# A change to a kernel

A Trainium2 kernel in raw Bass. Each change is traced through the code before it is run; then its result is given, and at the end why.

## The inputs

From the reference program:

~~~python
kernel_name = 'mk_seq_postln_d1_jaxref_r8_8416f4'
_drawn_inputs = setup_inputs
def setup_inputs(seed: int=0):
    np.random.seed(seed)
    _w = jnp.asarray
    def _L0_attn_setup():
        import jax, jax.numpy as jnp
        import numpy as np
        INFTY_APPROX = 1e+30
        ROTARY_BASE = 10000.0
        D_HEAD = 128
        def rope(x, base=ROTARY_BASE):
            *_, length, width = x.shape
            half = width // 2
            positions = jnp.arange(length)[:, None].astype(jnp.float32)
            ang_freqs = jnp.power(base, -jnp.arange(half) / half)[None, :]
            radians = positions * ang_freqs
            cos = jnp.cos(radians).astype(x.dtype)[None, None]
            sin = jnp.sin(radians).astype(x.dtype)[None, None]
            even, odd = jnp.split(x, 2, axis=-1)
            return jnp.concatenate([even * cos - odd * sin, even * sin + odd * cos], axis=-1)
        key = jax.random.key(seed)
        ks = jax.random.split(key, 5)
        B, T, M, H, D = (2, 256, 128, 8, D_HEAD)
        x = jax.random.normal(ks[0], (B, T, M), dtype=jnp.float32)
        scale = M ** (-0.5)
        wq = jax.random.normal(ks[1], (M, H, D), dtype=jnp.float32) * scale
        wk = jax.random.normal(ks[2], (M, H, D), dtype=jnp.float32) * scale
        wv = jax.random.normal(ks[3], (M, H, D), dtype=jnp.float32) * scale
        wo = jax.random.normal(ks[4], (H, D, M), dtype=jnp.float32) * scale
        return {'x': x, 'wq': wq, 'wk': wk, 'wv': wv, 'wo': wo}
    _L0_attn_in = _L0_attn_setup()
    def _L0_ffn_setup():
        import jax, jax.numpy as jnp
        import numpy as np
        EPS = 1e-12
        def rms_norm(t, gamma):
            n = jnp.maximum(jnp.linalg.norm(t, axis=-1, keepdims=True), EPS)
            scale = jnp.sqrt(jnp.asarray(t.shape[-1], t.dtype))
            return t / n * scale * gamma
        key = jax.random.key(seed)
        ks = jax.random.split(key, 4)
        b, s, d = (4, 512, 128)
        e, t = (8, 64)
        hidden = 4 * d
        return {'x': jax.random.normal(ks[0], (b, s, d), dtype=jnp.float32), 'gamma_x': jnp.ones((d,), dtype=jnp.float32), 'gamma_slot': jnp.ones((d,), dtype=jnp.float32), 'slot_embeds': jax.random.normal(ks[1], (e, t, d), dtype=jnp.float32), 'w1': jax.random.normal(ks[2], (d, hidden), dtype=jnp.float32) * (1.0 / np.sqrt(d)), 'w2': jax.random.normal(ks[3], (hidden, d), dtype=jnp.float32) * (1.0 / np.sqrt(hidden))}
    _L0_ffn_in = _L0_ffn_setup()
    _d = {'L0_attn_x': _L0_attn_in['x'], 'L0_attn_wq': _L0_attn_in['wq'], 'L0_attn_wk': _L0_attn_in['wk'], 'L0_attn_wv': _L0_attn_in['wv'], 'L0_attn_wo': _L0_attn_in['wo'], 'L0_ffn_gamma_x': _L0_ffn_in['gamma_x'], 'L0_ffn_gamma_slot': _L0_ffn_in['gamma_slot'], 'L0_ffn_slot_embeds': _L0_ffn_in['slot_embeds'], 'L0_ffn_w1': _L0_ffn_in['w1'], 'L0_ffn_w2': _L0_ffn_in['w2']}
    _x0 = _d['L0_attn_x']
    _d['L0_attn_x'] = jax.random.normal(jax.random.fold_in(jax.random.key(seed), 1), (8, 1024, 128), dtype=_x0.dtype)
    del _x0
    return _d
def setup_inputs(seed=0):
    import zlib
    import numpy as np
    out = dict(_drawn_inputs(seed))
    spreads = {'L0_ffn_gamma_x': (1.0, 0.2), 'L0_ffn_gamma_slot': (1.0, 0.2)}
    factors = {}
    for name, (base, spread) in spreads.items():
        noise = np.random.default_rng([zlib.crc32(name.encode()), seed]).standard_normal(out[name].shape)
        drawn = base * np.exp(spread * noise) if base else spread * noise
        out[name] = jnp.asarray(drawn.astype(out[name].dtype))
    for name, factor in factors.items():
        out[name] = (out[name] * factor).astype(out[name].dtype)
    return out
~~~

## The kernel

This version passes the check below. Parts that the changes do not touch are left out, as marked.

~~~python
from contextlib import ExitStack
import numpy as np
import concourse.bass as bass
from concourse import mybir
P = 128
BANK = 512
ALU = mybir.AluOpType
ACT = mybir.ActivationFunctionType
AX = mybir.AxisListType
F32 = mybir.dt.float32
F32R = mybir.dt.float32r
BF16 = mybir.dt.bfloat16
# ... lines 13 to 19 left out
    def sb(self, name, shape, dt):
        return self.ctx.enter_context(self.nc.sbuf_tensor(name, shape, dt))
    def ps(self, name, shape):
        return self.ctx.enter_context(self.nc.psum_tensor(name, shape, F32))
    def sem(self, name):
        return self.ctx.enter_context(self.nc.semaphore(name))
def matmul_split(pe, out, stat_hi, stat_lo, mov_hi, mov_lo, start, stop):
    pe.matmul(out, stat_hi, mov_hi, start=start, stop=False, skip_group_check=True)
    pe.matmul(out, stat_hi, mov_lo, start=False, stop=False, skip_group_check=True)
    return pe.matmul(out, stat_lo, mov_hi, start=False, stop=stop, skip_group_check=True)
def wait_apart(eng, sem, value, ticks):
    eng.wait_ge(sem, value)
    eng.sem_inc(ticks, 1)
def f32(ap):
    return ap.bitcast(F32)
# ... lines 35 to 42 left out
def prepare_block(nc, x, wq, wk, wv, wo, rope_c, rope_s, kept):
    B, T, M = x.shape
    H = wq.shape[1]
    NT = T // P
    with ExitStack() as ctx:
# ... lines 48 to 75 left out
        def _(act):
# ... lines 77 to 80 left out
            act.activation(kept.x_whole[:, :], ps_x[:, :], ACT.Copy).then_inc(x_copied, 1)
            act.wait_ge(x_copied, 1)
            act.activation(kept.x_t[:, 0, :], kept.x_whole[:, :], ACT.Copy).then_inc(x_hi, 1)
            act.wait_ge(wv_turned, 1)
            act.activation(wv_t[:, :, :], ps_w[:, 0, :].rearrange("p (h m) -> p h m", h=H),
                           ACT.Copy).then_inc(wv_copied, 1)
            act.wait_ge(wvo_made, 1)
            act.activation(kept.wvo[:, :, :], ps_w[:, 1, :].rearrange("p (h m) -> p h m", h=H),
                           ACT.Copy).then_inc(wvo_copied, 1)
        @block.vector
        def _(dve):
            for i, (hi, lo, scale) in enumerate(((WQ_HI, WQ_LO, 1.0 / P), (WK_HI, WK_LO, 1.0))):
                dve.wait_ge(w_landed[i], 16)
                raw = w_raw[:, i, :].rearrange("p (h d) -> p h d", h=H)
                dve.tensor_scalar(kept.w[:, :, hi, :], raw, scale, None, ALU.mult).then_inc(qk_split, 1)
                dve.wait_ge(qk_split, 2 * i + 1)
                dve.scalar_tensor_tensor(kept.w[:, :, lo, :], raw, scale, f32(kept.w[:, :, hi, :]),
                                         ALU.mult, ALU.subtract).then_inc(qk_split, 1)
                if i == 0:
                    dve.wait_ge(x_hi, 1)
                    dve.tensor_tensor(kept.x_t[:, 1, :], kept.x_whole[:, :], f32(kept.x_t[:, 0, :]),
                                      ALU.subtract).then_inc(x_lo, 1)
# ... lines 103 to 119 left out
def rope_tables(T, D):
    half = D // 2
# ... lines 122 to 139 left out
def attention_block(nc, x, kept, y_t, B, H, T):
    NT = T // P
    D = P
# ... lines 143 to 150 left out
    PARTS = ((1, slice(0, T)), (0, slice(6 * P, T)), (0, slice(0, 6 * P)))
    with ExitStack() as ctx:
# ... lines 153 to 168 left out
        neg_max = s.sb("neg_max", [P, 2, NT], F32)
# ... lines 170 to 175 left out
        ps_slot = s.ps("ps_slot", [P, 2, T])
        ps_turn = s.ps("ps_turn", [P, 2, BANK])
        ps_y = s.ps("ps_y", [P, 2, BANK])
# ... lines 179 to 184 left out
        turned = s.sem("turned")
        v_half = s.sem("v_half")
        pv_done = s.sem("pv_done")
        maxed = s.sem("maxed")
# ... lines 189 to 192 left out
        turn_lo = s.sem("turn_lo")
# ... lines 194 to 196 left out
        exped = s.sem("exped")
# ... lines 198 to 203 left out
        def turn_views(bank_no, par, part=0):
            at = 0
            bank = (bank_no + par * NB_TURN) % 2
            for t, j0, j1 in TURN_BANKS[bank_no][1]:
                c = (t % 4) * P
                src = ps_turn[:, bank, at:at + (j1 - j0) * P].rearrange("p (j c) -> p j c", c=P)
                if t < 4:
                    yield pt_low[:, part, j0:j1, c:c + P], src
                elif j0 == 0:
                    yield pt_split[:, part, :, c:c + P], src
# ... lines 214 to 218 left out
        def _(sp):
# ... lines 220 to 228 left out
            def swap(which, raw_count):
                sp.wait_ge(qk_raw, raw_count)
                for half in range(2):
                    sp.dma_start(swapped[which][64 * half:64 * half + 64, :],
                                 unrot[which][64 - 64 * half:128 - 64 * half, :]).then_inc(swap_landed[which], 16)
            sp.sem_inc(w_landed[0], 32)
# ... lines 235 to 240 left out
            def head(b, head_no, par, next_w, new_x):
# ... lines 242 to 246 left out
                else:
                    sp.sem_inc(x_landed[par], 32)
                swap(0, head_no * 2 + 3)
                swap(1, head_no * 2 + 4)
            def batch(b, more):
# ... lines 252 to 259 left out
                else:
                    sp.sem_inc(x_rows_landed, 16)
                sp.wait_ge(y_copied, b + 2)
                sp.dma_start(y_t[b, :, :], y_out[:, :]).then_inc(y_free, 16)
            with sp.Fori(0, B - 2) as b:
                batch(b, True)
            for b in range(B - 2, B):
                batch(b, False)
            sp.wait_ge(y_free, 16 * B + 1)
            for par in range(2):
                sp.wait_ge(w_landed[par], 32 * (B * H // 2 + 1))
                sp.wait_ge(x_landed[par], 32 * (B * H // 2 + 1))
        @block.gpsimd
        def _(pool):
# ... lines 274 to 284 left out
            def mul_cos_k(count):
                wait_apart(pool, qk_raw, count * 2, ticks)
                pool.tensor_tensor(rot[1][:, :], unrot[1][:, :], kept.rope[:, 0, :], ALU.mult).then_inc(cos_made[1], 1)
            def mul_sin(which, count):
                wait_apart(pool, swap_landed[which], count * 32, ticks)
                pool.tensor_tensor(swapped[which][:, :], swapped[which][:, :], kept.rope[:, 1, :],
                                   ALU.mult).then_inc(sin_made[which], 1)
            def norm(head_no, par, slot_no):
                wait_apart(pool, inverted, head_no * 6 + slot_no + 1, ticks)
                for t in SLOT_TILES[slot_no]:
                    tile = probs[:, p_at[t]:p_at[t] + width[t]]
                    pool.tensor_scalar(tile, tile, inv[:, par, stat_col[t]:stat_col[t] + 1], 1.0,
                                       ALU.mult, ALU.mult).then_inc(normed, 1)
# ... lines 298 to 312 left out
            with pool.Fori(0, B) as b:
                wait_apart(pool, x_hi, b + 1, ticks)
                pool.tensor_tensor(kept.x_t[:, 1, :], kept.x_whole[:, :], f32(kept.x_t[:, 0, :]),
                                   ALU.subtract).then_inc(x_lo, 1)
# ... lines 317 to 320 left out
        def _(act):
            def exp(head_no, par, slot_no):
                for i, t in enumerate(SLOT_TILES[slot_no]):
                    c = stat_col[t]
                    act.wait_ge(maxed, head_no * NT + c + 1)
                    src = slot(SCORE_FILLS[slot_no], par)[:, i * BANK:i * BANK + width[t]]
                    last = act.activation(probs[:, p_at[t]:p_at[t] + width[t]], src, ACT.Exp,
                                          bias=neg_max[:, par, c:c + 1], accum_out=sums[:, par, c:c + 1])
                last.then_inc(exped, 1)
            def raw(which, fill_no, fill, par):
                act.wait_ge(filled, fill_no)
                act.activation(unrot[which][:, :], slot(fill, par), ACT.Copy).then_inc(qk_raw, 1)
            def split_hi(part, par, count):
                act.wait_ge(rotated[part], count)
                which, cols = PARTS[part]
                act.activation(qk[par][which][:, 0, cols], rot[which][:, cols], ACT.Copy).then_inc(hi_made[part], 1)
            def split_v_hi(count, fill, par, v_par):
                act.wait_ge(v_half, count)
                act.activation(v_low[v_par][:, 0, :], slot(fill, par)[:, 0:BANK], ACT.Copy).then_inc(v_hi, 1)
            def copy_turn(head_no, par, bank_no):
                act.wait_ge(turned, head_no * NB_TURN + bank_no + 1)
                for dst, src in turn_views(bank_no, par):
                    last = act.activation(dst, src, ACT.Copy)
                last.then_inc(turn_copied, 1)
            act.sem_inc(turn_copied, 2)
            act.sem_inc(y_copied, 1)
# ... lines 347 to 354 left out
            def head(head_no, par):
                nxt = 1 - par
                for part in (K_ALL, Q_FIRST, Q_REST):
                    act.wait_ge(lo_made[part], head_no + 1)
                raw(0, head_no * FILLS + F_Q, F_Q, par)
                raw(1, head_no * FILLS + F_K, F_K, par)
# ... lines 361 to 370 stand in the diff
                copy_turn(head_no, par, 7)
                exp(head_no, par, 4)
                split_hi(K_ALL, nxt, head_no + 2)
                exp(head_no, par, 5)
                copy_turn(head_no, par, 8)
                split_hi(Q_FIRST, nxt, head_no + 2)
                copy_turn(head_no, par, 9)
                copy_turn(head_no, par, 10)
# ... lines 379 to 381 left out
            with act.Fori(0, B) as b:
# ... lines 383 to 385 left out
                for half in range(2):
                    act.activation(kept.x_whole[:, half * BANK:(half + 1) * BANK], ps_turn[:, half, :],
                                   ACT.Copy).then_inc(x_copied, 1)
                act.wait_ge(x_copied, b * 2 + 2)
                act.activation(kept.x_t[:, 0, :], kept.x_whole[:, :], ACT.Copy).then_inc(x_hi, 1)
# ... lines 391 to 395 left out
                act.activation(y_out[:, :].rearrange("p (g c) -> p g c", g=2), ps_y[:, :, :],
                               ACT.Copy).then_inc(y_copied, 1)
        @block.vector
        def _(dve):
            def rowmax(head_no, par, slot_no):
                fill = SCORE_FILLS[slot_no]
                dve.wait_ge(filled, head_no * FILLS + fill)
                for i, t in enumerate(SLOT_TILES[slot_no]):
                    c = stat_col[t]
                    dve.tensor_reduce(neg_max[:, par, c:c + 1], slot(fill, par)[:, i * BANK:i * BANK + width[t]],
                                      AX.X, ALU.max, negate=True).then_inc(maxed, 1)
            def invert(head_no, par, slot_no):
                dve.wait_ge(exped, head_no * 6 + slot_no + 1)
# ... lines 409 to 411 left out
            def mul_cos_q(count):
                dve.wait_ge(qk_raw, count * 2 - 1)
                dve.tensor_tensor(rot[0][:, :], unrot[0][:, :], kept.rope[:, 0, :], ALU.mult).then_inc(cos_made[0], 1)
            def rotate_add(part, count):
                which, cols = PARTS[part]
                dve.wait_ge(cos_made[which], count)
                dve.wait_ge(sin_made[which], count)
                dve.tensor_tensor(rot[which][:, cols], rot[which][:, cols], swapped[which][:, cols],
                                  ALU.add).then_inc(rotated[part], 1)
            def split_lo(part, par, count):
                dve.wait_ge(hi_made[part], count)
                which, cols = PARTS[part]
                dve.tensor_tensor(qk[par][which][:, 1, cols], rot[which][:, cols], f32(qk[par][which][:, 0, cols]),
                                  ALU.subtract).then_inc(lo_made[part], 1)
            def split_turn(head_no, par, bank_no):
                dve.wait_ge(turn_copied, head_no * NB_TURN + (bank_no + 3))
                for (hi, src), (lo, _) in zip(turn_views(bank_no, par, 0), turn_views(bank_no, par, 1)):
                    last = dve.tensor_tensor(lo, src, f32(hi), ALU.subtract)
                last.then_inc(turn_lo, 1)
            def first_tiles(head_no, par, first=False):
                rotate_add(Q_REST, head_no + 1)
                if not first:
                    split_turn(head_no - 1, 1 - par, 9)
                    split_turn(head_no - 1, 1 - par, 10)
# ... lines 436 to 440 left out
            def split_v_lo(count, fill, par, v_par):
                dve.wait_ge(v_hi, count)
                dve.tensor_tensor(v_low[v_par][:, 1, :], slot(fill, par)[:, 0:BANK], f32(v_low[v_par][:, 0, :]),
                                  ALU.subtract).then_inc(v_lo, 1)
            def copy_v_high(fill_count, fill, par, v_par):
                dve.wait_ge(filled, fill_count)
                dve.tensor_copy(v_high[v_par][:, :], slot(fill, par)[:, BANK:T]).then_inc(v_copied, 1)
# ... lines 448 to 454 left out
            dve.sem_inc(turn_lo, 2)
            first_tiles(0, 0, True)
            def head(head_no, par):
                nxt = 1 - par
                mul_cos_q(head_no + 2)
                rowmax(head_no, par, 2)
# ... lines 461 to 469 stand in the diff
                split_turn(head_no, par, 6)
                invert(head_no, par, 4)
                rotate_add(K_ALL, head_no + 2)
# ... lines 473 to 476 left out
                split_turn(head_no, par, 8)
                split_lo(Q_FIRST, nxt, head_no + 2)
                first_tiles(head_no + 1, nxt)
            with dve.Fori(0, B) as b:
# ... lines 481 to 484 left out
        def _(pe):
            INPUTS = [(w_in[i], x_in[i], wvo_in[i][:, :], xw_in[i]) for i in range(2)]
            FIRST = (kept.w[:, 0, :, :], kept.x_t, kept.wvo[:, 0, :], kept.x_whole)
            def project_qk(which, inputs, fill, par):
                hi, lo = ((WQ_HI, WQ_LO), (WK_HI, WK_LO))[which]
                w, xt, _, _ = inputs
                for c in range(2):
                    cols = slice(c * BANK, (c + 1) * BANK)
                    last = matmul_split(pe, slot(fill, par)[:, cols], w[:, hi, :], w[:, lo, :],
                                        xt[:, 0, cols], xt[:, 1, cols], True, True)
                last.then_inc(filled, 1)
            def project_v(inputs, fill, par, half):
                _, _, wvo, xw = inputs
                for t in range(4 * half, 4 * half + 4):
                    cols = slice(t * P, (t + 1) * P)
                    last = pe.matmul(slot(fill, par)[:, cols], xw[:, cols], wvo,
                                     start=True, stop=True)
                last.then_inc((v_half, filled)[half], 1)
            def scores(of_par, slot_no, fill, par):
                q, k = qk[of_par]
                for i, t in enumerate(SLOT_TILES[slot_no]):
                    rows = slice(t * P, (t + 1) * P)
                    for c0 in range(0, width[t], BANK):
                        n = min(BANK, width[t] - c0)
                        out = slot(fill, par)[:, i * BANK + c0:i * BANK + c0 + n]
# ... lines 510 to 519 left out
            def turn(b, head_no, par, slot_no):
                c = max(stat_col[t] for t in SLOT_TILES[slot_no])
                pe.wait_ge(normed, head_no * NT + c + 1)
                if slot_no == 0:
                    pe.wait_ge(x_copied, b * 2 + 2)
                for bank_no, (from_slot, parts) in enumerate(TURN_BANKS):
                    if from_slot != slot_no:
                        continue
                    pe.wait_ge(turn_copied, head_no * NB_TURN + bank_no + 1)
                    if (bank_no - 2) % NB_TURN in SPLIT_BANKS:
                        splits = {0: 1, 1: 2}.get(bank_no) or 3 + SPLIT_BANKS.index(bank_no - 2)
                        pe.wait_ge(turn_lo, head_no * NB_SPLIT + splits)
                    bank, at = (bank_no + par * NB_TURN) % 2, 0
                    for t, j0, j1 in parts:
                        for j in range(j0, j1):
                            last = pe.transpose(ps_turn[:, bank, at:at + P],
                                                probs[:, p_at[t] + j * P:p_at[t] + (j + 1) * P], ident[:, :])
                            at += P
                    last.then_inc(turned, 1)
            def weigh(par, g, j_first, j_end):
                for j in range(j_first, j_end):
                    own = slice(j * P, (j + 1) * P)
                    c0 = max(0, j - 4 * g) * P
                    if j < 4:
                        probs_t = pt_split if g else pt_low
                        last = matmul_split(pe, ps_y[:, g, c0:BANK], v_low[par][:, 0, own], v_low[par][:, 1, own],
                                            probs_t[:, 0, j, c0:BANK], probs_t[:, 1, j, c0:BANK], False, False)
                    else:
                        last = pe.matmul(ps_y[:, g, c0:BANK], v_high[par][:, (j - 4) * P:(j - 3) * P], pt_high[:, j - 4, c0:BANK],
# ... lines 549 to 566 left out
            def head(b, head_no, par, inputs):
# ... lines 568 to 570 left out
                pe.wait_ge(exped, head_no * 6 + 1)
                project_qk(0, INPUTS[nxt], F_Q, par)
                pe.wait_ge(exped, head_no * 6 + 2)
                project_qk(1, INPUTS[nxt], F_K, par)
                pe.wait_ge(qk_raw, head_no * 2 + 3)
                pe.wait_ge(lo_made[Q_REST], head_no + 1)
                scores(par, 2, F_S5, par)
# ... lines 578 to 588 stand in the diff
                pe.wait_ge(v_lo, head_no + 2)
                pe.wait_ge(v_copied, head_no + 2)
                scores(par, 5, F_S32, par)
                pe.wait_ge(turn_copied, head_no * NB_TURN + 2 + BANKS_HIGH)
                pe.wait_ge(turn_lo, head_no * NB_SPLIT + 4 + 2)
                weigh(par, 1, 0, 4)
                turn(b, head_no, par, 4)
                weigh(par, 1, 4, 8)
                turn(b, head_no, par, 5)
                pe.wait_ge(lo_made[K_ALL], head_no + 2)
                pe.wait_ge(lo_made[Q_FIRST], head_no + 2)
                pe.wait_ge(exped, head_no * 6 + 5)
                scores(nxt, 0, F_S7_NEXT, par)
                pe.wait_ge(exped, head_no * 6 + 6)
                scores(nxt, 1, F_S6_NEXT, par)
                pe.wait_ge(turn_copied, head_no * NB_TURN + 2 + NB_TURN)
                pe.wait_ge(turn_lo, head_no * NB_SPLIT + NB_SPLIT + 2)
                weigh(par, 0, 0, 4).then_inc(pv_done, 1)
            with pe.Fori(0, B) as b:
                pe.wait_ge(x_rows_landed, b * 16 + 16)
                pe.wait_ge(turn_copied, b * (H * NB_TURN) + 2)
                pe.wait_ge(turn_lo, b * (H * NB_SPLIT) + 2)
# ... lines 611 to 625 left out
def ffn_block(nc, x, y_t, gamma_x, gamma_slot, slots, w1, w2, out):
    B, T, D = x.shape
    N = slots.shape[0] * slots.shape[1]
    F = w1.shape[1]
    NT, NC, FC = T // P, N // P, F // P
    assert D == P and N == BANK and F == BANK and NT == 8 and B % 2 == 0 and B >= 4
    with ExitStack() as ctx:
        s = Scope(nc, ctx)
        y_in = s.sb("y_in", [P, T], F32)
        x_row = s.sb("x_row1", [P, NT, D], F32)
        res = s.sb("res", [P, NT, D], F32)
        x1 = [s.sb(f"x1_{i}", [P, NT, D], F32) for i in range(2)]
        z_row = [s.sb(f"z_row{i}", [P, NT, D], F32) for i in range(2)]
        z_t = s.sb("z_t", [P, 2, T], F32R)
# ... lines 640 to 650 stand in the diff
        mv = s.sb("mv", [P, 2, NT, 2], F32)
        neg_mean = s.sb("neg_mean", [P, 2, NT], F32)
        rstd = s.sb("rstd", [P, 2, NT], F32)
# ... lines 654 to 657 left out
        neg_max = s.sb("neg_max1", [P, 4 + NT], F32)
# ... lines 659 to 664 left out
        w2_in = s.sb("w2_in", [P, FC, D], F32)
        w1_s = s.sb("w1_s", [P, 2, F], F32R)
        se_raw = s.sb("se_raw", [P, NC, D], F32)
        se_sq = s.sb("se_sq", [P, NC, D], F32)
        se_row = s.sb("se_row", [P, NC, D], F32)
        se_t = s.sb("se_t", [P, 2, N], F32R)
        ps_slot = s.ps("ps_slot1", [P, 2, T])
        ps_turn = s.ps("ps_turn1", [P, 2, BANK])
        ps_acc = s.ps("ps_acc", [P, 2, BANK])
        w_landed, in_landed = s.sem("w_landed1"), s.sem("in_landed_f")
        consts, setup, se_norm = s.sem("consts1"), s.sem("setup"), s.sem("se_norm")
# ... lines 676 to 692 stand in the diff
        def slot(fill):
            return ps_slot[:, (fill - 1) % 2, :]
        def count(b, fill):
            return b * FFN_FILLS + (2 + fill)
        def row_tile(i, k):
            src = slot(F_ROWS[k])
# ... lines 699 to 710 stand in the diff
        @block.sync
        def _(sp):
            def load(b):
# ... lines 714 to 729 left out
            with sp.Fori(1, B - 2) as b:
# ... lines 731 to 733 left out
            for b in range(B - 3, B):
                store(b)
            sp.wait_ge(out_free, 16 * B + 1)
        @block.gpsimd
        def _(pool):
# ... lines 739 to 741 left out
            pool.sem_inc(out_made, 1)
# ... lines 743 to 747 left out
            def step(ins, base):
# ... lines 749 to 751 left out
            def mean_rstd(which, base):
                step(pool.tensor_scalar(neg_mean[:, which, :], mv[:, which, :, 0], -1.0, 1.0, ALU.mult, ALU.mult), base)
                step(pool.tensor_scalar(power[:, which, :], mv[:, which, :, 1], LN_EPS, 1.0, ALU.add, ALU.mult), base)
                step(pool.tensor_tensor(rstd[:, which, :], power[:, which, :], minus_half[:, :], ALU.pow), base)
            def first_norm(stats_count, base):
                wait_apart(pool, stats_b, stats_count, ticks)
                mean_rstd(0, base)
                step(pool.tensor_tensor(rms[:, :], mv[:, 0, :, 1], rstd[:, 0, :], ALU.mult), base)
                step(pool.tensor_tensor(rms[:, :], rms[:, :], rstd[:, 0, :], ALU.mult), base)
                step(pool.tensor_scalar(rms[:, :], rms[:, :], 1e-24 / D, 1.0, ALU.max, ALU.mult), base)
                step(pool.tensor_tensor(rms[:, :], rms[:, :], minus_half[:, :], ALU.pow), base)
                pool.tensor_tensor(z_scale[:, :], rms[:, :], rstd[:, 0, :], ALU.mult).then_inc(norm1_known, 1)
# ... lines 764 to 766 left out
            def output_rows(b):
                wait_apart(pool, out_free, b * 16 + 1, ticks)
                for t in range(NT):
                    pool.tensor_scalar(out_row[:, t, :], res2[:, t, :], neg_mean[:, 1, t:t + 1],
                                       rstd[:, 1, t:t + 1], ALU.add, ALU.mult).then_inc(out_made, 1)
            def norm_rows(b, i):
                wait_apart(pool, inverted, b * 12 + i + 1, ticks)
                _, row = row_tile(i, 0)
                pool.tensor_scalar(row, row, inv[:, i:i + 1], 1.0, ALU.mult, ALU.mult).then_inc(normed, 1)
            pool.wait_ge(setup, NC)
            step(pool.tensor_scalar(rms[:, 0:NC], rms[:, 0:NC], 1e-24, 1.0, ALU.max, ALU.mult), 0)
            step(pool.tensor_tensor(rms[:, 0:NC], rms[:, 0:NC], minus_half[:, 0:NC], ALU.pow), 0)
            for c in range(NC):
                last = pool.tensor_scalar(se_row[:, c, :], se_raw[:, c, :], rms[:, c:c + 1], float(D) ** 0.5,
                                          ALU.mult, ALU.mult)
# ... lines 782 to 785 left out
            def batch(b, par, first, ahead):
                base = 0 if first else (b - 1) * per_batch
                if not first:
# ... lines 789 to 795 left out
                if not first:
# ... lines 797 to 799 left out
                if not first:
                    output_rows(b - 1)
            batch(0, 0, True, True)
            with pool.Fori(0, B // 2 - 1) as pair:
                batch(pair * 2 + 1, 1, False, True)
                batch(pair * 2 + 2, 0, False, True)
            batch(B - 1, 1, False, False)
            second_norm(B - 1, (B - 2) * per_batch)
            output_rows(B - 1)
        @block.scalar
        def _(act):
            def exp(b, k):
                for i in ROW_TILES[k]:
                    act.wait_ge(maxed, b * 12 + i + 1)
# ... lines 814 to 877 stand in the diff
            for c in range(NC):
                dve.tensor_tensor_reduce(se_sq[:, c, :], se_raw[:, c, :], se_raw[:, c, :], 1.0, 0.0,
                                         ALU.mult, ALU.add, rms[:, c:c + 1]).then_inc(setup, 1)
            dve.tensor_tensor(gamma_both[:, :], gammas[:, 0:1], gammas[:, 1:2], ALU.mult).then_inc(setup, 1)
            dve.tensor_copy(w1_s[:, 0, :], w1_raw[:, :]).then_inc(setup, 1)
            def add1(fill_count, fill, adds):
                dve.wait_ge(in_landed, adds * 32)
                dve.wait_ge(filled, fill_count)
# ... lines 886 to 892 stand in the diff
                                  x1[par][:, :, :], ALU.add).then_inc(added2, 1)
            def row_stats(which, adds):
                src, added, tiles_done, done = ((res, added1, stats_a, stats_b), (res2, added2, stats2_a, stats2_b))[which]
                dve.wait_ge(added, adds)
# ... lines 897 to 899 left out
                wait_apart(dve, tiles_done, adds, dve_ticks)
# ... lines 901 to 903 left out
            def z_rows(par, adds):
                dve.wait_ge(norm1_known, adds)
                for t in range(NT):
                    last = dve.tensor_scalar(z_row[par][:, t, :], res[:, t, :], neg_mean[:, 0, t:t + 1],
                                             z_scale[:, t:t + 1], ALU.add, ALU.mult)
                last.then_inc(z_made, 1)
            def x1_rows(par, tiles):
                for t in tiles:
                    last = dve.tensor_scalar(x1[par][:, t, :], res[:, t, :], neg_mean[:, 0, t:t + 1],
                                             rstd[:, 0, t:t + 1], ALU.add, ALU.mult)
                last.then_inc(x1_made, 1)
            def split_zt(splits, fill):
                dve.wait_ge(zt_hi, splits)
                dve.tensor_tensor(z_t[:, 1, :], slot(fill), f32(z_t[:, 0, :]), ALU.subtract).then_inc(zt_lo, 1)
            def rowmax(b, k):
                dve.wait_ge(filled, count(b, F_ROWS[k]))
                for i in ROW_TILES[k]:
                    src, _ = row_tile(i, k)
                    dve.tensor_reduce(neg_max[:, i:i + 1], src, AX.X, ALU.max, negate=True).then_inc(maxed, 1)
            def invert(b, k):
# ... lines 924 to 937 stand in the diff
                                  ALU.mult).then_inc(slot_in_hi, 1)
# ... lines 939 to 947 stand in the diff
            dve.tensor_tensor(w1_s[:, 1, :], w1_raw[:, :], f32(w1_s[:, 0, :]), ALU.subtract).then_inc(setup, 1)
            dve.wait_ge(turned, 1)
# ... lines 950 to 981 stand in the diff
                if ahead:
                    row_stats(0, b + 2)
# ... lines 984 to 1000 stand in the diff
            with dve.Fori(0, B // 2 - 1) as pair:
# ... lines 1002 to 1008 stand in the diff
        def _(pe):
            pe.wait_ge(consts, 3)
            def transposes(dst, src, done):
                for t in range(NT):
                    last = pe.transpose(dst(t), src[:, t * P:(t + 1) * P], ident[:, :])
                last.then_inc(done, 1)
            def in_slot(fill):
                return lambda t: slot(fill)[:, t * P:(t + 1) * P]
            def rows(k):
                for i in ROW_TILES[k]:
                    dst, _ = row_tile(i, k)
                    if i < 4:
                        own = slice(i * P, (i + 1) * P)
                        for c in range(2):
                            cols = slice(c * BANK, (c + 1) * BANK)
                            last = matmul_split(pe, dst[:, cols], se_t[:, 0, own], se_t[:, 1, own],
                                                z_t[:, 0, cols], z_t[:, 1, cols], True, True)
                    else:
                        own = slice((i - 4) * P, (i - 3) * P)
                        last = matmul_split(pe, dst, z_t[:, 0, own], z_t[:, 1, own],
                                            se_t[:, 0, :], se_t[:, 1, :], True, True)
                last.then_inc(filled, 1)
            def turn(b, k):
# ... lines 1032 to 1043 stand in the diff
                                            row[:, (blocks + j) * P:(blocks + j + 1) * P], ident[:, :])
                    last.then_inc(turned, 1)
            def sum_slots(par, tiles):
                for t in tiles:
# ... lines 1048 to 1068 stand in the diff
                    last = matmul_split(pe, slot(fill)[:, i * BANK:(i + 1) * BANK], w1_s[:, 0, own], w1_s[:, 1, own],
                                        slot_in[:, 0, :], slot_in[:, 1, :], True, True)
                last.then_inc(filled, 1)
            def z_transposes(par, fill):
# ... lines 1073 to 1077 left out
            for c in range(NC):
                last = pe.transpose(ps_turn[:, 0, c * P:(c + 1) * P], se_row[:, c, :], ident[:, :])
            last.then_inc(turned, 1)
            pe.wait_ge(z_made, 1)
            z_transposes(0, F_ZT)
# ... lines 1083 to 1096 stand in the diff
                turn(b, 1)
# ... lines 1098 to 1107 stand in the diff
                    transposes(in_slot(F_TOKENS), y_in, filled)
                else:
                    pe.sem_inc(filled, 1)
                turn(b, 3)
                pe.wait_ge(exped, b * 8 + 4)
                rows(4)
# ... lines 1114 to 1121 stand in the diff
                turn(b, 4)
                pe.wait_ge(exped, b * 8 + 5)
                rows(6)
                sum_slots(par, range(NT // 2, NT)).then_inc(slots_summed, 1)
                turn(b, 5)
                pe.wait_ge(exped, b * 8 + 6)
                rows(7)
                pe.wait_ge(slot_in_lo, b + 1)
                pe.wait_ge(exped, b * 8 + 7)
                hidden(F_H01, 0)
                turn(b, 6)
                pe.wait_ge(exped, b * 8 + 8)
                hidden(F_H23, 1)
                turn(b, 7)
# ... lines 1136 to 1140 left out
                for n in range(NC):
                    own = slice(n * P, (n + 1) * P)
                    for c in range(FC):
                        last = pe.matmul(ps_acc[:, 1, own], hid[:, c, own], w2_in[:, c, :],
                                         start=c == 0, stop=c == FC - 1)
                last.then_inc(proc_summed, 1)
            batch(0, 0, True, True)
            with pe.Fori(0, B // 2 - 1) as pair:
# ... lines 1149 to 1157 stand in the diff
    y_t = nc.dram_tensor("y_t", (B, M, T), F32, kind="Internal").ap()
    with ExitStack() as ctx:
        kept = Kept(Scope(nc, ctx), H, T)
        prepare_block(nc, x, wq, wk, wv, wo, rope_c, rope_s, kept)
        attention_block(nc, x, kept, y_t, B, H, T)
# ... lines 1163 to 1178 left out
~~~

## The check

Each version is built for the chip and then run in the instruction-level simulator with its race detector on. The run must end, and the outputs must be finite and agree with the reference within bounds. A version can fail by a data race, a semaphore race, a deadlock, NaN or inf, wrong values, a read of memory that it has not written, or a refusal by the build. The simulator fills memory that was never written with NaN and refuses most reads of bytes that still belong to an earlier tile.

## Change 1, to the kernel above

~~~diff
--- before.py
+++ after.py
@@ -361,10 +361,10 @@
                 copy_turn(head_no, par, 0)
                 exp(head_no, par, 2)
                 copy_turn(head_no, par, 1)
+                copy_turn(head_no, par, 2)
+                copy_turn(head_no, par, 3)
                 exp(head_no, par, 3)
                 split_v_hi(head_no + 2, F_V, par, nxt)
-                copy_turn(head_no, par, 2)
-                copy_turn(head_no, par, 3)
                 copy_turn(head_no, par, 4)
                 copy_turn(head_no, par, 5)
                 copy_turn(head_no, par, 6)
@@ -461,9 +461,9 @@
                 split_turn(head_no, par, 0)
                 invert(head_no, par, 2)
                 rowmax(head_no, par, 3)
+                split_turn(head_no, par, 2)
                 invert(head_no, par, 3)
                 split_v_lo(head_no + 2, F_V, par, nxt)
-                split_turn(head_no, par, 2)
                 split_turn(head_no, par, 4)
                 copy_v_high(head_no * FILLS + F_V, F_V, par, nxt)
                 rowmax(head_no, par, 4)
@@ -578,11 +578,11 @@
                 turn(b, head_no, par, 0)
                 pe.wait_ge(qk_raw, head_no * 2 + 4)
                 scores(par, 3, F_S4, par)
+                turn(b, head_no, par, 1)
                 pe.wait_ge(exped, head_no * 6 + 3)
                 project_v(INPUTS[nxt], F_V, par, 0)
-                turn(b, head_no, par, 1)
+                turn(b, head_no, par, 2)
                 project_v(INPUTS[nxt], F_V, par, 1)
-                turn(b, head_no, par, 2)
                 pe.wait_ge(exped, head_no * 6 + 4)
                 scores(par, 4, F_S10, par)
                 turn(b, head_no, par, 3)
@@ -640,11 +640,10 @@
         rows_n = s.sb("rows_n", [P, 4, T], F32)
         rows_s = s.sb("rows_s", [P, 4, N], F32)
         disp = s.sb("disp", [P, NT, N], F32)
-        comb = s.sb("comb", [P, 2, NC, T], F32R)
+        comb = s.sb("comb", [P, NC, T], F32)
         slot_in = s.sb("slot_in", [P, 2, N], F32R)
         hid = s.sb("hid", [P, FC, N], F32)
-        proc = s.sb("proc", [P, 2, NC * D], F32R)
-        o_t = s.sb("o_t", [P, T], F32)
+        proc = s.sb("proc", [P, NC * D], F32)
         res2 = s.sb("res2", [P, NT, D], F32)
         out_row = s.sb("out_row", [P, NT, D], F32)
         stats = s.sb("stats", [P, 2, NT, 6], F32)
@@ -676,17 +675,18 @@
         ticks, dve_ticks = s.sem("ticks1"), s.sem("dve_ticks")
         filled, turned = s.sem("filled1"), s.sem("turned1")
         slots_summed, proc_summed = s.sem("slots_summed"), s.sem("proc_summed")
-        out_summed, out_turned = s.sem("out_summed"), s.sem("out_turned")
+        out_summed = s.sem("out_summed")
         maxed, inverted = s.sem("maxed1"), s.sem("inverted1")
         added1, added2 = s.sem("added1"), s.sem("added2")
         stats_a, stats_b = s.sem("stats_a"), s.sem("stats_b")
         z_made, x1_made = s.sem("z_made"), s.sem("x1_made")
         stats2_a, stats2_b = s.sem("stats2_a"), s.sem("stats2_b")
-        disp_dve, turn_lo, zt_lo = s.sem("disp_dve"), s.sem("turn_lo1"), s.sem("zt_lo")
-        slot_in_hi, slot_in_lo, proc_lo = s.sem("slot_in_hi"), s.sem("slot_in_lo"), s.sem("proc_lo")
-        exped, disp_act, turn_hi = s.sem("exped1"), s.sem("disp_act"), s.sem("turn_hi1")
+        se_split, zt_lo = s.sem("se_split"), s.sem("zt_lo")
+        slot_in_hi, slot_in_lo = s.sem("slot_in_hi"), s.sem("slot_in_lo")
+        exped = s.sem("exped1")
+        copied = [s.sem("copied_act"), s.sem("copied_dve")]
         zt_hi, gelued = s.sem("zt_hi"), s.sem("gelued")
-        proc_hi, o_copied = s.sem("proc_hi"), s.sem("o_copied")
+        proc_copied = s.sem("proc_copied")
         normed = s.sem("normed1")
         ln_step, norm1_known = s.sem("ln_step"), s.sem("norm1_known")
         out_made, out_free = s.sem("out_made"), s.sem("out_free")
@@ -699,12 +699,12 @@
             if i < 4:
                 return src, rows_n[:, i, :]
             return src[:, (i % 2) * BANK:(i % 2 + 1) * BANK], rows_s[:, i % 4, :]
-        def disp_view(bank_no):
-            c, half = bank_no // 2, bank_no % 2
-            return disp[:, 4 * half:4 * half + 4, c * P:(c + 1) * P]
-        def comb_view(bank_no, part):
+        def turn_dst(bank_no):
+            if bank_no < 8:
+                c, half = bank_no // 2, bank_no % 2
+                return disp[:, 4 * half:4 * half + 4, c * P:(c + 1) * P]
             t = bank_no - 8
-            return comb[:, part, :, t * P:(t + 1) * P]
+            return comb[:, :, t * P:(t + 1) * P]
         def turn_src(bank_no):
             return ps_turn[:, bank_no % 2, :].rearrange("p (j c) -> p j c", c=P)
         block = ctx.enter_context(nc.Block())
@@ -814,64 +814,52 @@
                     src, row = row_tile(i, k)
                     last = act.activation(row, src, ACT.Exp, bias=neg_max[:, i:i + 1], accum_out=sums[:, i:i + 1])
                 last.then_inc(exped, 1)
-            def wait_turned(b, bank_no):
+            def copy_turn(b, bank_no):
                 act.wait_ge(turned, b * 16 + (bank_no + 2))
-            def copy_disp(b, bank_no):
-                wait_turned(b, bank_no)
-                act.activation(disp_view(bank_no), turn_src(bank_no), ACT.Copy).then_inc(disp_act, 1)
-            def split_comb(b, step):
-                for bank_no in (2 * step, 2 * step + 1):
-                    wait_turned(b, bank_no)
-                    act.activation(comb_view(bank_no, 0), turn_src(bank_no), ACT.Copy).then_inc(turn_hi, 1)
+                act.activation(turn_dst(bank_no), turn_src(bank_no), ACT.Copy).then_inc(copied[0], 1)
             def split_zt(fill_count, fill):
                 act.wait_ge(filled, fill_count)
                 act.activation(z_t[:, 0, :], slot(fill), ACT.Copy).then_inc(zt_hi, 1)
-            def split_proc(b):
+            def copy_proc(b):
                 act.wait_ge(proc_summed, b + 1)
-                act.activation(proc[:, 0, :], ps_acc[:, 1, :], ACT.Copy).then_inc(proc_hi, 1)
-            def copy_out(b, half):
-                act.wait_ge(out_summed, b * 2 + (half + 1))
-                act.activation(o_t[:, half * BANK:(half + 1) * BANK], ps_acc[:, half, :], ACT.Copy).then_inc(o_copied, 1)
+                act.activation(proc[:, :], ps_acc[:, 1, :], ACT.Copy).then_inc(proc_copied, 1)
             def gelu(b, fill, half):
                 act.wait_ge(filled, count(b, fill))
                 for i in range(2):
                     act.activation(hid[:, 2 * half + i, :], slot(fill)[:, i * BANK:(i + 1) * BANK],
                                    ACT.Gelu).then_inc(gelued, 1)
+            act.sem_inc(copied[0], 1)
             split_zt(2, F_ZT)
             def batch(b, first, ahead):
                 if not first:
-                    split_proc(b - 1)
+                    copy_proc(b - 1)
                 exp(b, 0)
                 exp(b, 1)
-                if not first:
-                    copy_out(b - 1, 0)
-                copy_disp(b, 0)
-                copy_disp(b, 2)
+                copy_turn(b, 0)
+                copy_turn(b, 2)
                 exp(b, 2)
                 exp(b, 3)
-                if not first:
-                    copy_out(b - 1, 1)
-                copy_disp(b, 4)
-                copy_disp(b, 6)
+                copy_turn(b, 4)
+                copy_turn(b, 6)
                 exp(b, 4)
                 exp(b, 5)
-                split_comb(b, 4)
+                copy_turn(b, 8)
+                act.wait_ge(turned, b * 16 + (9 + 2))
                 exp(b, 6)
-                split_comb(b, 5)
+                copy_turn(b, 10)
+                act.wait_ge(turned, b * 16 + (11 + 2))
                 exp(b, 7)
                 gelu(b, F_H01, 0)
-                split_comb(b, 6)
+                copy_turn(b, 12)
                 gelu(b, F_H23, 1)
-                split_comb(b, 7)
+                copy_turn(b, 14)
                 if ahead:
                     split_zt(count(b, F_ZT), F_ZT)
             batch(0, True, True)
             with act.Fori(1, B - 1) as b:
                 batch(b, False, True)
             batch(B - 1, False, False)
-            split_proc(B - 1)
-            copy_out(B - 1, 0)
-            copy_out(B - 1, 1)
+            copy_proc(B - 1)
         @block.vector
         def _(dve):
             dve.wait_ge(w_landed, 80)
@@ -886,7 +874,7 @@
                 dve.tensor_tensor(res[:, :, :], slot(fill).rearrange("p (t m) -> p t m", m=D), x_row[:, :, :],
                                   ALU.add).then_inc(added1, 1)
             def add2(par, adds):
-                dve.wait_ge(out_turned, adds)
+                dve.wait_ge(out_summed, adds)
                 dve.wait_ge(x1_made, adds * 2)
                 dve.wait_ge(out_made, (adds - 1) * NT + 1)
                 dve.tensor_tensor(res2[:, :, :], ps_acc[:, :, :].rearrange("p h (t m) -> p (h t) m", m=D),
@@ -924,14 +912,9 @@
                 dve.wait_ge(exped, b * 8 + (k + 1))
                 i, n = ROW_TILES[k][0], len(ROW_TILES[k])
                 dve.reciprocal(inv[:, i:i + n], sums[:, i:i + n]).then_inc(inverted, n)
-            def copy_disp(b, bank_no):
+            def copy_turn(b, bank_no):
                 dve.wait_ge(turned, b * 16 + (bank_no + 2))
-                dve.tensor_copy(disp_view(bank_no), turn_src(bank_no)).then_inc(disp_dve, 1)
-            def split_comb(b, step):
-                for bank_no in (2 * step, 2 * step + 1):
-                    dve.wait_ge(turn_hi, b * 8 + (bank_no - 8 + 1))
-                    dve.tensor_tensor(comb_view(bank_no, 1), turn_src(bank_no), f32(comb_view(bank_no, 0)),
-                                      ALU.subtract).then_inc(turn_lo, 1)
+                dve.tensor_copy(turn_dst(bank_no), turn_src(bank_no)).then_inc(copied[1], 1)
             def split_slot_in(b):
                 dve.wait_ge(slots_summed, b + 1)
                 dve.tensor_scalar(slot_in[:, 0, :], ps_acc[:, 0, :], gammas[:, 0:1], None,
@@ -939,9 +922,6 @@
                 dve.wait_ge(slot_in_hi, b + 1)
                 dve.scalar_tensor_tensor(slot_in[:, 1, :], ps_acc[:, 0, :], gammas[:, 0:1],
                                          f32(slot_in[:, 0, :]), ALU.mult, ALU.subtract).then_inc(slot_in_lo, 1)
-            def split_proc(b):
-                dve.wait_ge(proc_hi, b + 1)
-                dve.tensor_tensor(proc[:, 1, :], ps_acc[:, 1, :], f32(proc[:, 0, :]), ALU.subtract).then_inc(proc_lo, 1)
             add1(1, F_TOKENS, 1)
             row_stats(0, 1)
             dve.wait_ge(setup, NC + 2)
@@ -950,32 +930,29 @@
             dve.tensor_scalar(se_t[:, 0, :], ps_turn[:, 0, :], gamma_both[:, 0:1], None, ALU.mult).then_inc(setup, 1)
             dve.wait_ge(setup, NC + 4)
             dve.scalar_tensor_tensor(se_t[:, 1, :], ps_turn[:, 0, :], gamma_both[:, 0:1], f32(se_t[:, 0, :]),
-                                     ALU.mult, ALU.subtract).then_inc(turn_lo, 1)
-            dve.memset(neg_max[:, :], 0.0).then_inc(turn_lo, 1)
-            dve.wait_ge(turn_lo, 2)
+                                     ALU.mult, ALU.subtract).then_inc(se_split, 1)
+            dve.sem_inc(copied[1], 1)
             z_rows(0, 1)
             split_zt(1, F_ZT)
             def batch(b, par, first, ahead):
-                if not first:
-                    split_proc(b - 1)
                 rowmax(b, 0)
                 rowmax(b, 1)
                 invert(b, 0)
                 x1_rows(par, range(NT // 2))
                 invert(b, 1)
                 x1_rows(par, range(NT // 2, NT))
-                copy_disp(b, 1)
+                copy_turn(b, 1)
                 rowmax(b, 2)
-                copy_disp(b, 3)
+                copy_turn(b, 3)
                 invert(b, 2)
                 rowmax(b, 3)
                 invert(b, 3)
-                copy_disp(b, 5)
+                copy_turn(b, 5)
                 if not first:
                     add2(1 - par, b)
                 if ahead:
                     add1(count(b, F_TOKENS), F_TOKENS, b + 2)
-                copy_disp(b, 7)
+                copy_turn(b, 7)
                 rowmax(b, 4)
                 rowmax(b, 5)
                 invert(b, 4)
@@ -984,17 +961,17 @@
                 invert(b, 5)
                 if not first:
                     row_stats(1, b)
-                split_comb(b, 4)
+                copy_turn(b, 9)
                 rowmax(b, 6)
                 invert(b, 6)
                 split_slot_in(b)
                 rowmax(b, 7)
-                split_comb(b, 5)
+                copy_turn(b, 11)
                 invert(b, 7)
                 if ahead:
                     z_rows(1 - par, b + 2)
-                split_comb(b, 6)
-                split_comb(b, 7)
+                copy_turn(b, 13)
+                copy_turn(b, 15)
                 if ahead:
                     split_zt(b + 2, F_ZT)
             batch(0, 0, True, True)
@@ -1002,7 +979,6 @@
                 batch(pair * 2 + 1, 1, False, True)
                 batch(pair * 2 + 2, 0, False, True)
             batch(B - 1, 1, False, False)
-            split_proc(B - 1)
             add2(1, B)
             row_stats(1, B)
         @block.tensor
@@ -1032,12 +1008,7 @@
                 for bank_no in (2 * k, 2 * k + 1):
                     i, blocks = (k, bank_no % 2 * 4) if k < 4 else (bank_no - 4, 0)
                     pe.wait_ge(normed, b * 12 + (i + 1))
-                    if bank_no < 2:
-                        pe.wait_ge(turn_lo, b * 8 + (bank_no + 1))
-                    elif bank_no < 10:
-                        pe.wait_ge((disp_act, disp_dve)[bank_no % 2], b * 4 + bank_no // 2)
-                    else:
-                        pe.wait_ge(turn_lo, b * 8 + (bank_no - 10 + 3))
+                    pe.wait_ge(copied[bank_no % 2], b * 8 + (bank_no // 2 + 1))
                     _, row = row_tile(i, k)
                     for j in range(4):
                         last = pe.transpose(ps_turn[:, bank_no % 2, j * P:(j + 1) * P],
@@ -1048,21 +1019,17 @@
                     last = pe.matmul(ps_acc[:, 0, :], z_row[par][:, t, :], disp[:, t, :],
                                      start=t == 0, stop=t == NT - 1, skip_group_check=True)
                 return last
-            def sum_out(half):
-                cols = slice(half * BANK, (half + 1) * BANK)
-                for c in range(NC):
-                    own = slice(c * P, (c + 1) * P)
-                    last = matmul_split(pe, ps_acc[:, half, :], proc[:, 0, own], proc[:, 1, own],
-                                        comb[:, 0, c, cols], comb[:, 1, c, cols], c == 0, c == NC - 1)
-                last.then_inc(out_summed, 1)
-            def out_half(b, half):
+            def sum_out(b, half):
                 if half == 0:
-                    pe.wait_ge(proc_lo, b + 1)
-                    pe.wait_ge(turn_lo, b * 8 + 10)
-                sum_out(half)
-            def turn_out(b):
-                pe.wait_ge(o_copied, b * 2 + 2)
-                transposes(lambda t: ps_acc[:, t // 4, t % 4 * P:(t % 4 + 1) * P], o_t, out_turned)
+                    pe.wait_ge(proc_copied, b + 1)
+                    pe.wait_ge(copied[0], b * 8 + 9)
+                    pe.wait_ge(copied[1], b * 8 + 9)
+                for t in range(4 * half, 4 * half + 4):
+                    for c in range(NC):
+                        last = pe.matmul(ps_acc[:, half, t % 4 * P:(t % 4 + 1) * P], comb[:, c, t * P:(t + 1) * P],
+                                         proc[:, c * P:(c + 1) * P], start=c == 0, stop=c == NC - 1)
+                if half == 1:
+                    last.then_inc(out_summed, 1)
             def hidden(fill, half):
                 for i in range(2):
                     own = slice((2 * half + i) * P, (2 * half + i + 1) * P)
@@ -1083,14 +1050,14 @@
             def batch(b, par, first, ahead):
                 pe.wait_ge(zt_lo, b + 1)
                 if first:
-                    pe.wait_ge(turn_lo, 2)
+                    pe.wait_ge(se_split, 1)
                     pe.wait_ge(added1, 1)
                 rows(0)
                 if not first:
                     pe.wait_ge(gelued, b * FC)
                 rows(1)
                 if not first:
-                    out_half(b - 1, 0)
+                    sum_out(b - 1, 0)
                 turn(b, 0)
                 pe.wait_ge(exped, b * 8 + 1)
                 rows(2)
@@ -1098,10 +1065,8 @@
                 pe.wait_ge(exped, b * 8 + 2)
                 rows(3)
                 if not first:
-                    out_half(b - 1, 1)
+                    sum_out(b - 1, 1)
                 turn(b, 2)
-                if not first:
-                    turn_out(b - 1)
                 pe.wait_ge(exped, b * 8 + 3)
                 if ahead:
                     pe.wait_ge(in_landed, b * 32 + 64)
@@ -1114,8 +1079,8 @@
                 if ahead:
                     pe.wait_ge(added1, b + 2)
                 rows(5)
-                pe.wait_ge(disp_act, b * 4 + 4)
-                pe.wait_ge(disp_dve, b * 4 + 4)
+                pe.wait_ge(copied[0], b * 8 + 5)
+                pe.wait_ge(copied[1], b * 8 + 5)
                 if not first:
                     pe.wait_ge(added2, b)
                 sum_slots(par, range(NT // 2))
@@ -1149,9 +1114,8 @@
                 batch(pair * 2 + 1, 1, False, True)
                 batch(pair * 2 + 2, 0, False, True)
             batch(B - 1, 1, False, False)
-            out_half(B - 1, 0)
-            out_half(B - 1, 1)
-            turn_out(B - 1)
+            sum_out(B - 1, 0)
+            sum_out(B - 1, 1)
 def build(nc, x, wq, wk, wv, wo, gamma_x, gamma_slot, slots, w1, w2, rope_c, rope_s, out):
     B, T, M = x.shape
     H = wq.shape[1]
~~~

### Trace

Step 1. The diff, hunk by hunk.
- Attention ACT: copies of turn banks 2 and 3 move before `exp(…, 3)` (`ps_turn`, `turn_copied`).
- Attention DVE: `split_turn(2)` moves before `invert(3)` (`turn_lo`, `inverted`).
- Attention PE: `turn(1)` moves before V half 0, and `turn(2)` before V half 1.
- FFN buffers: `comb` and `proc` become one F32 part each; `o_t` goes.
- FFN semaphores: `copied[0..1]`, `se_split` and `proc_copied` replace nine old ones.
- FFN view: `turn_dst` merges the two views.
- FFN ACT: copies even banks 0..14, with bare waits on banks 9 and 11.
- FFN DVE: copies odd banks 1..15; `split_proc`, the `neg_max` memset and `wait_ge(turn_lo, 2)` go; `add2` waits `out_summed`.
- FFN PE: `sum_out` writes token rows directly; `turn_out` goes.

Step 2. Attention: can the new order close a cycle? PE issues S4 scores, `turn(1)` (banks 2, 3), V half 0, `turn(2)` (banks 4, 5), V half 1. For head 0, bank 2 needs `turn_copied` 3 (2 initial plus bank 0) and `turn_lo` 3. Bank 3 needs 4, which is ACT's copy 1, after `exp 2`. `exp 2` needs S5 scores, filled earlier on PE. Bank 4 needs `turn_copied` 5 (copy 2) and, if `SPLIT_BANKS` runs 0, 2, 4, 6, … as the DVE calls suggest, `turn_lo` 4 (splits 0 and 2). Bank 5 needs 6, which is copy 3. ACT makes copies 2 and 3 straight after copy 1, needing only `turn(1)`. DVE reaches split 2 after `rowmax(3)`, whose S4 fill precedes `turn(1)`. `turn(2)` also needs `normed` of slot 2, from `invert(2)`, ahead of all that. The Pool queue's order is left out, but slot 2's inversion depends on nothing that moved later. No cycle appears.

Step 3. V path: is `split_v_hi` touching a bank that PE writes? `v_half` follows half 0 in columns 0:512; half 1 writes columns 512:1024, the next 2 KiB bank. `turn(2)` writes `ps_turn`. Half 0 still waits `exped` h*6+3 for the slot, and `copy_v_high` still waits `filled`. The banks are disjoint.

Step 4. Does copy 2 overwrite `pt_split` or `pt_low` too early? It waits `turned` h*11+3, incremented by a PE transpose behind the previous head's last `weigh`. The Trainium skill's TensorE page states that matmuls complete in program order. Bank order on each engine is unchanged, so the counts keep their meaning for head 1 and the last head.

Step 5. FFN turn counts. `copied[0]` starts at 1 by `act.sem_inc` and gains 8 per batch; `copied[1]` likewise on DVE. PE waits `b * 8 + (bank_no // 2 + 1)`. Batch 0: banks 0 and 1 need 1, bank 2 needs 2 (bank 0 copied), bank 15 needs 8 (bank 13 copied). Batch 1: bank 0 needs 9, all eight ACT copies. Batch 7: bank 14 needs 64, which is 1+56+7. Each physical bank has one copier, so ACT and DVE never meet there.

Step 6. `copied[0]` is raised before setup reads `ps_turn` bank 0. Can batch 0 transpose over it? PE first waits `se_split` 1, raised by the low half of `se_t`, the second read; the first is ordered by `wait_ge(setup, NC + 4)`. That wait also covers both halves of `w1_s` for the later `hidden`. The removed memset fed nothing: all 12 `neg_max` columns are written by `rowmax` before `exp` reads them.

Step 7. Row reuse now that ACT copies only even banks. `exp 6` (tiles 8, 9) overwrites `rows_s` 0 and 1, which banks 8 and 9 read; `wait_ge(turned, b*16 + 11)` follows bank 9. `exp 7` has the wait for bank 11. Next batch's `exp 0..1` write `rows_n`, read long before bank 14. Its `exp 4..5` write `rows_s`, including the tile of bank 15; `copy_turn(b+1, 0)` has by then waited (b+1)*16+2, past bank 15. DVE's last copy waits b*16+17, so Pool's reads of `inv` precede the next `invert` through `normed` and `turned`.

Step 8. FFN progress. Turn 4 needs banks 6 and 7, copied before `exp 4` and `rowmax(4)`. Turn 5 needs 8 and 9: ACT copies 8 after `exp 5`, DVE copies 9 before `rowmax(6)`. Turn 6 needs 10 and 11, copied before `exp 7` and `invert 7`. ACT's bare wait on bank 11 needs turn 5, which needs no `exp 7`. `z_rows` keeps its place before copy 13. Turn 7 needs 12 and 13; bank 12 is copied between the two gelus, and `hidden(F_H23)` does not wait for it. The chain advances.

Step 9. Destinations. Banks 0..7 fill `disp` by the old formula. Bank 8+t writes `comb[:, :, t*P:(t+1)*P]`, a [P,4,128] view matching the source. `sum_slots` waits 8b+5 on both: 1 plus four copies in this batch, covering all of `disp`.

Step 10. `sum_out` arithmetic: stationary `comb[:, c, tokens]` is slots by tokens, moving `proc[:, c*P:…]` is slots by D, so the product is tokens by D, summed over four slot blocks. Four 128-column groups share a bank, run one after another. Each `start` clears the written-bits, not the data, as the Trainium skill's PSUM page states, and finished groups keep their sums. Both operands are F32 in SBUF, as in the passing `sum_slots`; output fits the bank. Dropping hi/lo splits for F32 loses no precision here.

Step 11. `sum_out` ordering. In batch b it waits `proc_copied` b and both `copied` at (b-1)*8+9, all eight copies. Bank 1 of `ps_acc` was read by `copy_proc`, covered by that wait; bank 0 by `split_slot_in`, covered by `slot_in_lo` before `hidden`. `out_summed` gains one per batch after half 1, and `add2` waits `adds`. Its view `p (h t) m` matches `half, t % 4 * P`. PE waits `added2` b before `sum_slots` rewrites `ps_acc`. Could `comb` be overwritten early? Copies 8 and 9 wait for turn 4, behind both halves on PE. `proc` is rewritten only after `proc_summed`, also behind them. The tail calls both halves, then `add2(1, B)` needs `out_summed` 8: seven plus one.

Step 12. Removed names: none remains in printed code; left-out lines such as 1136 to 1140 are not visible. SBUF use shrinks.

Step 13. No fault was found. The riskiest new access is next batch's exponent into `rows_s` and the `comb` read in `sum_out`; the first is closed by `act.wait_ge(turned, b * 16 + (bank_no + 2))`, the second by the two waits at `b * 8 + 9`. The forecast is a pass, with residual doubt about the unseen Pool order.

Verdict before the run: it passes the check (chance of passing: 90 in 100).

### Result

The version failed with a semaphore race.

~~~text
SemaphoreRace: PE (I-4228) increments semaphore 165:filled1 from 90 to 91 and is not ordered after DVE (I-3171)'s wait for it >= 90, which can be met by PE (I-4198) (incremented it to 90) and also by this update: on hardware the wait may pass after either.
~~~

## Trying a fix

The message sets PE's increment of `filled1` from 90 to 91 against DVE's wait for 90. The printed calls suggest 12 fills a batch, so `count(7, F_ROWS[3])` is likely 7 * 12 + 2 + 4 = 90: `rowmax(7, 3)`. PE I-4198 is then the end of `rows(3)`, and I-4228 is `pe.sem_inc(filled, 1)`, which replaces the token fill when `ahead` is false. That bare increment is run by the sequencer and does not wait for the matmul to complete. Its preceding waits reach only slot 2: `exped` b * 8 + 3, `normed` b * 12 + 3, and `copied` b * 8 + 3. All can be met before `rowmax(3)` waits. Formerly `turn_out(b - 1)` waited for `o_copied` (b - 1) * 2 + 2, raised by a copy that ACT issued after `exp(b, 3)`, hence behind `rowmax(3)`; the change removed it. A repair can order the bare increment behind that wait. `exped` b * 8 + 4 supplies this chain, without restoring the removed buffer.

~~~diff
--- before.py
+++ after.py
@@ -1073,4 +1073,5 @@
                     transposes(in_slot(F_TOKENS), y_in, filled)
                 else:
+                    pe.wait_ge(exped, b * 8 + 4)
                     pe.sem_inc(filled, 1)
                 turn(b, 3)
~~~

`exp(b, 3)` runs after `maxed` from `rowmax(b, 3)`, so the added wait places the increment behind DVE's wait for 90. It closes no cycle: that exponent needs `rows(3)` and turns 0 and 1, all already issued, and not `turn(b, 3)`. No count changes. The first fault could hide another in the tail or in left-out lines, but the `sum_out` waits cover the visible accesses, so a pass is likely. Chance of passing: 90 in 100.

The patched version passed the check.

The run confirms that the wait on `exped` removes the race and that nothing else in this check fails; the patched version was not run on a chip. It cures the fault. It gives up no part of the change: `turn(b, 3)`, the next call, already waits for `normed`, which through `inverted` needs the same `exp(b, 3)`. `FFN_FILLS` is not printed, so twelve fills a batch is read from the calls; that the increment is this one is borne out by the run, since the only line added stands directly before it. No other printed place shows the slip.

## Why change 1 failed

The message applies this rule: an increment that a wait did not count is safe when it is ordered after the wait, or after the increments that the wait counted. It races when it is ordered after neither and the wait can be met by it in place of a counted one, as here. The Trainium skill's PSUM page says that semaphore ops run on the sequencer, which waits for dispatch, not completion. Before the change, PE in batch b called `turn_out(b - 1)`, whose wait for `o_copied` at (b - 1) * 2 + 2, that is b * 2, covered this. On a chip the bare increment could release `rowmax` while `rows(3)` is in flight, and unfinished PSUM would be read (not run).

The trace in hindsight. Step 1 recorded only that "`turn_out` goes", and no later step listed the wait that went with it. Step 11 checked `out_summed` and `add2` but never asked what `o_copied` had ordered on PE. Step 8 ran the FFN chain for progress only, and no step visited `pe.sem_inc(filled, 1)` in the `else` branch of the last batch.

The trace treated the removal of a PSUM round trip as a matter of its data alone. With `ahead` true the increment rides on a transpose, and PE matmuls complete in order; the bare increment has no such cover.

Step 1 also miscounted: eight old semaphores go (`out_turned`, `disp_dve`, `turn_lo`, `proc_lo`, `disp_act`, `turn_hi`, `proc_hi`, `o_copied`), not nine. Step 13 named the wrong places as riskiest.

To carry over. When a change deletes a stage together with its cross-engine wait, follow that wait back to every older wait it implied, then check each later increment that relied on one of them, in the last-trip branch too, against the waits for lower counts: if such a wait can be met by it in place of a counted one, it must come after the wait or after the increments that the wait counts. A bare `sem_inc` deserves the first look, because the completion order of the engine's earlier instructions does not cover it.
